# A change to a kernel

A Trainium2 kernel in raw Bass. Each change is traced through the code before it is run; then its result is given, and at the end why.

## The inputs

The reference program's inputs, by name, type and shape:

~~~text
L0_attn_a_hidden_states: float32 [8, 512, 256]
L0_attn_a_xp_mu: float32 [256]
L0_attn_a_xp_W1: float32 [160, 256]
L0_attn_a_xp_W2: float32 [256, 160]
L0_attn_a_x_bias: float32 [5, 256]
L0_attn_a_r_W: float32 [512, 256]
L0_attn_a_w_A: float32 [64, 256]
L0_attn_a_w_B: float32 [512, 64]
L0_attn_a_w_b: float32 [512]
L0_attn_a_k_W: float32 [512, 256]
L0_attn_a_v_W: float32 [256, 256]
L0_attn_a_g_A: float32 [64, 256]
L0_attn_a_g_B: float32 [256, 64]
L0_attn_a_g_b: float32 [256]
L0_attn_a_bonus: float32 [4, 128]
L0_attn_a_gn_w: float32 [256]
L0_attn_a_gn_b: float32 [256]
L0_attn_a_o_W: float32 [256, 256]
L0_attn_b_ln1_g: float32 [256]
L0_attn_b_ln1_b: float32 [256]
L0_attn_b_Wqkv: float32 [256, 768]
L0_attn_b_bqkv: float32 [768]
L0_attn_b_Wo: float32 [256, 256]
L0_attn_b_bo: float32 [256]
L0_attn_b_ln2_g: float32 [256]
L0_attn_b_ln2_b: float32 [256]
L0_attn_b_W1: float32 [256, 1024]
L0_attn_b_b1: float32 [1024]
L0_attn_b_W2: float32 [1024, 256]
L0_attn_b_b2: float32 [256]
L0_ffn_W_exp: float32 [256, 1024]
L0_ffn_b_exp: float32 [1024]
L0_ffn_up_weights: float32 [10, 512, 2, 2]
L0_ffn_up_bias: float32 [1024]
L0_ffn_down_weights: float32 [10, 512, 2, 2]
L0_ffn_W_con: float32 [1024, 256]
L0_ffn_b_con: float32 [256]
L0_ffn_down_bias: float32 [256]
~~~

## The kernel

This version passes the check below. Parts that the changes do not touch are left out, as marked.

~~~python
from contextlib import ExitStack
import numpy as np
import concourse.bass as bass
from concourse import mybir
F32 = mybir.dt.float32
F32R = mybir.dt.float32r
BF16 = mybir.dt.bfloat16
U16 = mybir.dt.uint16
ALU = mybir.AluOpType
ACT = mybir.ActivationFunctionType
AX_X = mybir.AxisListType.X
P = 128
B, T, D = 8, 512, 256
NT = T // P
NC = D // P
H, DK, DV = 4, 128, 64
LR = 64
NMIX, RMIX = 5, 32
NH, HD = 16, 16
HG = 4
NG = NH // HG
FF = 1024
NF = FF // P
# ... lines 24 to 29 left out
HT = T // 2
# ... lines 31 to 33 left out
PAIRS = H // 2
# ... lines 35 to 37 left out
for _name, _n in (("mu", NC), ("xbias", NMIX * NC), ("w_b", H), ("bonus", H), ("gn_w", NC), ("gn_b", NC),
                  ("ln1_g", NC), ("ln1_b", NC), ("ln2_g", NC), ("ln2_b", NC), ("bq", NG // 2), ("bk", NG // 2),
                  ("b1", NF), ("up_b", NF), ("minus_row", 2), ("gate_b", NC), ("low_rows", 1), ("high_rows", 1), ("value_bias", NG // 2)):
# ... lines 41 to 43 left out
def up(tag, hf, *ms):
    return [("up", tag, hf, m) for m in ms]
def dn(tag, t, *qs):
    return [("dn", tag, t, q) for q in qs]
def blend(*pairs):
    return [(kind, n, c) for n, c in pairs for kind in ("blend", "mix")]
# ... lines 50 to 58 stand in the diff
    o += level(7) + dn("M", 1, 0, 1) + [("kt", h) for h in range(H)] + dn("M", 1, 2, 3) + [("norm", "G", 1), ("xbg",)]
    o += [("s", 0), ("zt", "G", 0), ("s", 1), ("s", 2)] + up("G", 0, 0, 1)
    o += [("o", 0), ("norm", "N", 0), ("o", 1), ("norm", "N", 1), ("zt", "G", 1)] + up("G", 0, 2, 3) + up("G", 1, 0)
    o += [("ogt", c) for c in range(NC)] + up("G", 1, 1, 2)
    o += [("ao", 0), ("norm", "F", 0), ("ao", 1), ("norm", "F", 1), ("xbf",)] + up("G", 1, 3) + [("clear_maxes",)]
    o += dn("G", 0, 0, 1) + [("zt", "F", 0)] + dn("G", 0, 2, 3) + [("zt", "F", 1)] + up("F", 0, 0, 1, 2, 3)
    o += [("norm", "A", 0)] + up("F", 1, 0, 1) + [("norm", "A", 1), ("zt", "A", 0)] + up("F", 1, 2, 3)
    o += [("zt", "A", 1), ("delta",), ("mix0",)] + dn("F", 0, 0, 1, 2, 3) + [("norm", "B", 0), ("z2", 0)]
    o += dn("F", 1, 0, 1, 2, 3) + [("zt", "B", 0)] + dn("G", 1, 0)
    o += [("proj", 0, 0, 0), ("proj", 0, 1, 0)] + dn("G", 1, 1, 2) + [("norm", "B", 1), ("z2", 1)]
    o += [("rot", 0, 0, "low"), ("rot", 0, 1, "low"), ("fold", 0, 0, "low"), ("half", 0, 0, "low"), ("roundq", 0, "low"),
          ("fold", 0, 1, "low"), ("half", 0, 1, "low"), ("roundk", 0, "low"), ("zt", "B", 1)] + dn("G", 1, 3)
    def later(step):
        kind, *at = step
        return (kind in ("wo", "xbm", "xbg", "divide")
                or kind in ("zt", "up", "dn", "norm") and at[0] in "MG")
    def batch(step):
        return old if later(step) else new if ahead_of(step) else cur
    return [(batch(s), *s) for s in o if batch(s) is not None]
def attention_steps(b, new):
    def halves(t):
        return [("half", t, i, "all") for i in range(2)]
    x5 = {"A": [("x5", 1, 0), ("x5", 2, 0)], "B": [("x5", 1, 1), ("x5", 2, 1)],
          "C": [("x5", 3, 0), ("x5", 0, 0), ("x5", 4, 0)], "D": [("x5", 3, 1), ("x5", 0, 1), ("x5", 4, 1)]}
    blends = {name: blend(*[s[1:] for s in group]) for name, group in x5.items()}
    mixed = {name: x5[name] + blends[name] for name in x5}
    o = [("proj", 0, 0, 1), ("proj", 0, 1, 1), ("rot", 0, 0, "high"), ("rot", 0, 1, "high")]
    o += [("fold", 0, 0, "high"), ("half", 0, 0, "high"), ("roundq", 0, "high")]
    o += [("fold", 0, 1, "high"), ("half", 0, 1, "high"), ("roundk", 0, "high")]
    if new is None:
        o += [("S", 0, "c"), ("vb", 0), ("S", 0, "a"), ("clear_values",), ("xbo",)] + halves(1)
        o += [("roundq", 1, "all"), ("S", 0, "b"), ("vb", 1), ("turn", 0)]
        for t in range(NG):
            o += [("E", t, "a")]
            o += [("divide", t - 1)] if t >= 1 else []
            o += [("S", t + 1, "a")] if t + 1 < NG else []
            if t == 0:
                o += [("proj", 1, 0, 0), ("proj", 1, 0, 1), ("rot", 1, 0, "all")]
# ... lines 97 to 138 left out
    return (step[0] in ("xl", "delta", "mix0", "x5", "blend", "mix", "wa", "k", "v", "ga")
            or step[0] in ("norm", "zt") and step[1] == "A")
# ... lines 141 to 144 left out
def woven(main, extra):
    share = [{"k": 1.0, "v": 1.0, "ga": 1.0, "w": 1.0, "g": 1.0, "r": 1.0, "A": 0.3, "kt": 0.3}.get(s[1], 0.0)
             for s in main]
    o, done, at = [], 0.0, 0
    for part, step in zip(share, main):
        done += part
        upto = round(len(extra) * done / sum(share))
        o += [step] + extra[at:upto]
        at = upto
    return o
def behind(o, step, new):
    at = o.index(step) + 1
    return o[:at] + new + o[at:]
def folded_into(main):
    def moved(o, anchor, steps):
        return behind([s for s in o if s not in steps], anchor, steps)
    low_rank = [[(0, kind, n, c) for n in (3, 0, 4) for kind in kinds]
                for c in range(NC) for kinds in (("x5",), ("blend", "mix"))]
    main = moved(main, (0, "k", 0, 1), low_rank[0] + low_rank[1])
    main = moved(main, (0, "k", 1, 1), low_rank[2] + low_rank[3])
    start, end = main.index((0, "wa")) + 1, main.index((0, "s", 0))
    ups = high_steps("hu") + [(0, "upb")]
    o = main[:start] + [(0, "fin", 2), (0, "fin", 3)] + woven(main[start:end], ups + high_steps("hd")) + main[end:]
    for step, new in (((0, "mix0"), low_steps("up")), ((0, "ga", 1), low_steps("down")),
                      ((0, "s", 2), [(0, "biases")]), ((0, "norm", "N", 1), [(0, "tw", 0), (0, "tw", 1)]),
                      ((0, "ogt", NC - 1), [(0, "tw", 2), (0, "tw", 3)]),
                      ((0, "clear_maxes"), [(0, "fin", 0), (0, "fin", 1)])):
        o = behind(o, step, new)
    return o
def first_half(main, attention):
    if B == 1:
        return main + attention
    early = [(1, "xl", 0), (1, "xl", 1)] + [(1, "x5", 1, c) for c in range(NC)]
    early += [(1, kind, 1, c) for c in range(NC) for kind in ("blend", "mix")]
# ... lines 179 to 193 stand in the diff
def heads(lv, i):
    return (2 * i, 2 * i + 1) if lv < SMALL else (i,)
def psum_keys(step):
    b, kind, *at = step
    if kind in ("k", "v", "ga"):
        return [(b, kind, *at[:-1])] if at[-1] == 0 else []
    if kind in ("x5", "xl", "wa", "w", "r", "A", "kt", "s", "o", "ogt", "ao", "wo", "zt", "up", "vb",
                "turn"):
        return [step]
    if kind == "g":
        return [(b, kind, c) for c in range(NC)]
    if kind == "dn":
        return [(b, "dn", *at[0:2])] if at[2] == 0 else []
    if kind == "proj":
# ... lines 208 to 212 left out
    if kind == "tw":
        return [step]
# ... lines 215 to 221 left out
PART = {"low": slice(0, HT), "high": slice(HT, T), "all": slice(0, T)}
BLENDS = [[step[2:] for step in PROGRAM if step[0:2] == (b, "blend")] for b in range(B)]
def hybrid_kernel(nc, io, out):
    bank_of, use_of, held, uses, holder = {}, {}, {}, [0] * RING, [None] * RING
    for n, key in enumerate(key for step in PROGRAM for key in psum_keys(step)):
# ... lines 227 to 230 left out
    with ExitStack() as ctx:
# ... lines 232 to 242 left out
        def one(s):
            s.made += 1
            return s.h, 1
# ... lines 246 to 248 left out
        w2a = sb("w_mix2a", [P, D])
        w2b = sb("w_mix2b", [2 * RMIX, D])
        wr = sb("w_r", [P, NC, H * DK])
        wk = sb("w_k", [P, NC, H * DK])
        wv = sb("w_v", [P, NC, H * DV])
        wwa = sb("w_decay_a", [P, NC, LR])
        wwb = sb("w_decay_b", [2 * LR, H * DK])
        wga = sb("w_gate_a", [P, NC, LR])
        wgb = sb("w_gate_b", [2 * LR, D])
        wo = sb("w_mixer_out", [P, NC, D])
        wup = sb("w_up", [P, NC, FF])
        wdn = sb("w_down", [P, NF, D])
        w_attn = sb("w_attention", [P, 4, NC, D])
# ... lines 262 to 268 left out
        bias_f = sb("bias_ffn", [P, D])
        bias_o = sb("bias_attn_out", [P, D])
        bias_m = sb("bias_mlp", [P, D])
        ident = sb("ident", [P, P])
        masks = sb("masks", [P, 3 * P + SMALL * SUB], BF16)
        identb = masks[:, 0:P]
        future = masks[:, P:2 * P]
        future_t = masks[:, 2 * P:3 * P]
        lmask = masks[:, 3 * P:].rearrange("p (l k) -> p l k", l=SMALL)
# ... lines 278 to 284 stand in the diff
        delta = sb("delta", [P, NC, T])
        mix = sb("mix", [P, 4, NC, T])
        xl0 = sb("xl0", [P, T])
        xl1 = sb("xl1", [2 * RMIX, T])
        stats = sb("stats", [P, NT, 6])
        mv = sb("mean_var", [P, NT, 2])
        rstd = sb("rstd", [P, 3, NT])
        power = sb("eps_and_power", [P, 2, NT])
        big = sb("big", [P, 16, T])
        dec = sb("decay", [P, H, T])
        dtree = sb("decay_blocks", [P, H, T])
        wat = sb("wa_t", [2 * LR, HT])
        gat = sb("ga_t", [2 * LR, HT])
        v = sb("v", [P, NT, H * DV])
        scores = sb("scores_t", [P, H, NT, P])
        blocks = sb("score_blocks", [P, H * NT, SUB])
        state = sb("state", [P, NT - 1, H, DV])
        gate = sb("gate", [P, NC, T])
        rqk = sb("qk_rounded", [P, 2, 2, T], F32R)
        vaug = sb("v_ones", [P, NF // 2 * T])
        inv = sb("inverse_sums", [P, 2, T // 32])
        maxes = sb("maxes", [P, 2, NT, P])
        qf, qu, kg = big[:, 0:4], big[:, 4:8], big[:, 8:12]
        kt = dec[:, :, :].rearrange("p h (c k) -> p h c k", c=NT)
# ... lines 309 to 318 stand in the diff
        ogate = mix[:, 1]
        gtanh = mix[:, 2]
        sines, shuffled = dtree[:, 0, :], [dtree[:, 1, :], dtree[:, 2, :]]
        turned_sums, inverse = dtree[:, 0, :], dtree[:, 3, :]
        qh = mix[:, 1:3].rearrange("p a c t -> p (a c) t")
        osum = [big[:, t, :] for t in range(NG)]
        z2 = on
        nrm = v[:, :, :].rearrange("p t d -> p (t d)").rearrange("p (c t) -> p c t", c=NC)
        x_head = delta[:, :, :].rearrange("p c t -> p (c t)").rearrange("p (t d) -> p t d", t=NT)
        dblk, at = {0: dec[:, :, :]}, 0
        for lv in range(1, 8):
            n = T >> lv
            dblk[lv] = dtree[:, :, at:at + n]
            at += n
        banks = ctx.enter_context(nc.psum_tensor("ring", [P, RING, T], F32))
# ... lines 334 to 339 stand in the diff
        x_in = sem("x_loaded", 16)
        x_out = sem("x_stored", 16)
        head_in = sem("x_for_norm_loaded", 16)
        ao_ready = sem("x_with_mixer", 2)
        f_ready = sem("x_with_ffn", 2)
        y2_ready = sem("y_with_attention", 2)
        m_ready = sem("x_with_block", 2)
        g_ready = sem("x_done", 2)
        xbf_ready = sem("x_plus_ffn_bias", 1)
        xbo_ready = sem("z_plus_attn_bias", 1)
        xbm_ready = sem("x_plus_mlp_bias", 2)
        xbg_ready = sem("x_plus_last_bias", 1)
        xs_step = sem("xs_step", 1)
        lns = tagged("ln_steps", LAYERS, 2 * NT)
# ... lines 354 to 358 left out
        z_ready = tagged("z_ready", LAYERS, NT)
        z2_ready = sem("z2_ready", NT)
# ... lines 361 to 368 left out
        ew_ready = sem("exp_w_ready", 2 * H)
        dec_ready = sem("decay_ready", H)
        tree_ready = sem("tree_ready", 7)
        kg_ready = sem("k_ready", H)
        qf_ready = sem("q_ready", H)
        qu_ready = sem("q_bonus_ready", H)
        kg_level = sem("k_level", 7 * H)
        qf_level = sem("q_level", 7 * H)
# ... lines 377 to 382 left out
        kt_ready = sem("k_rows_ready", H)
        state_ready = sem("state_ready", NT - 1)
# ... lines 385 to 398 left out
        qm_ready = sem("q_shifted", NG)
        pt_ready = sem("p_ready", NH * 3)
        pt_used = sem("p_used", 3 * NG)
        osum_ready = sem("osum_ready", NG)
        turned_ready = sem("sums_turned", NG)
        inv_ready = sem("sums_inverted", NG)
        inv_spread = sem("inverse_sums_spread", NG)
        divided = sem("outputs_divided", NG)
        attn_ready = sem("outputs_joined", NG // 2)
        def count(s, b, k):
            return s.h, b * s.per + k
        def filled_count(key):
            return full[bank_of[key]].h, use_of[key] + 1
# ... lines 412 to 526 left out
        sync_loads = [
# ... lines 528 to 531 left out
            (factors["up"], dflt["low_up"], low_up_in),
# ... lines 533 to 538 left out
            (wr[:, :, :], chunked(dflt["wr"]), mixer_w_in), (wo[:, :, :], chunked(dflt["wo"]), mixer_w_in),
# ... lines 540 to 542 left out
        pool_loads = [
            (rope[:, :, :], dflt["rope"].rearrange("(a p) n -> p a n", p=P), attn_w_in),
            (bias_f[:, :], spread(dflt["b_con"]), attn_w_in), (down_b[:, :], spread(dflt["down_b"]), attn_w_in),
            (bias_o[:, :], spread(dflt["bo"]), attn_w_in), (bias_m[:, :], spread(dflt["b2"]), attn_w_in),
# ... lines 547 to 550 left out
        out_dram = out.rearrange("b (t p) d -> b p t d", p=P)
        @block.sync
        def _(sp):
            for dst, src, landed in sync_loads:
                sp.dma_start(dst, src).then_inc(landed.h, 16)
            for b in range(B):
                if b + 1 < B:
                    sp.wait_ge(*count(mixd_ready, b, NMIX * NC))
                    sp.dma_start(x_head, x_dram[b + 1]).then_inc(head_in.h, 16)
                if b == 0:
                    sp.wait_ge(low_ready.h, 2 * (LOW - 1))
                    for dst, name in ((wq_b, "wq_b"), (wk_b, "wk_b"), (wv_b, "wv_b"), (wo_b, "wo_b")):
                        sp.dma_start(dst, chunked(dflt[name])).then_inc(qkv_w_in.h, 16)
                    sp.wait_ge(wup_ready.h, 4)
                    sp.wait_ge(upb_ready.h, 1)
                    sp.dma_start(wm1, chunked(dflt["wm1"])).then_inc(mlp_w_in.h, 16)
                    sp.dma_start(wm2, chunked(dflt["wm2"])).then_inc(mlp_w_in.h, 16)
                if b + 1 < B:
                    sp.wait_ge(*count(f_ready, b, 2))
# ... lines 570 to 578 stand in the diff
            nc.gpsimd.memset(zt[:, :, 0:1], 0.0).then_inc(*one(consts))
            nc.gpsimd.memset(power[:, 0, :], EPS).then_inc(*one(consts))
            nc.gpsimd.memset(power[:, 1, :], -0.5).then_inc(*one(consts))
            nc.gpsimd.memset(scores[:, :, :, :], 0.0).then_inc(*one(consts))
            nc.gpsimd.memset(blocks[:, :, :], 0.0).then_inc(*one(consts))
# ... lines 584 to 587 left out
            def rsqrt(ready, var, dst, hf, step, step_n, done):
                pool.wait_ge(*ready)
                sl = slice(2 * hf, 2 * hf + 2)
                r = rstd[:, dst, sl]
                nc.gpsimd.tensor_tensor(r, var[:, sl], power[:, 0, sl], ALU.add).then_inc(*one(step))
# ... lines 593 to 596 left out
            def bank_full(key):
                return filled_count((b, *key))
            def plus(out_, a_, bias):
                return nc.gpsimd.tensor_tensor(out_, a_, bias[:, :].unsqueeze(1).to_broadcast([P, NT, D]),
                                               ALU.add)
            def norm(tag, hf):
                rsqrt(after(lns[tag], NT * (hf + 1)), mv[:, :, 1], 0, hf, rs_step[tag],
                      after(rs_step[tag], hf + 1), rs_ready[tag])
                if tag == "B":
                    rsqrt(after(lnb, 2 * hf + 2), rstd[:, 1, :], 2, hf, rb_step, after(rb_step, hf + 1), rb_ready)
            def mixed(n, c):
                pool.wait_ge(*after(mixd_ready, BLENDS[b].index((n, c)) + 1))
                dst = mix[:, MIX_SLOT[n], c, :]
                nc.gpsimd.tensor_tensor(dst, dst, zt[:, c, 1:T + 1], ALU.add).then_inc(*one(mix_ready))
            def differences():
                pool.wait_ge(*after(zt_ready["A"], 2))
                for c in range(NC):
                    nc.gpsimd.tensor_tensor(delta[:, c, :], zt[:, c, 0:T], zt[:, c, 1:T + 1],
                                            ALU.subtract).then_inc(*one(delta_ready))
            def tree():
                for lv in range(1, 8):
                    if lv == 1:
                        pool.wait_ge(*after(dec_ready, H))
# ... lines 620 to 624 left out
            def scaled_k(lv, i):
# ... lines 626 to 628 left out
                pool.wait_ge(*bank_full(("A", lv, i)))
                for h in heads(lv, i):
                    if lv > 1:
                        pool.wait_ge(*after(kg_level, (lv - 2) * H + h + 1))
# ... lines 633 to 641 left out
            def summed(u, i, part):
                n = ROTATIONS.index((u, i, part))
                cs = PART[part]
                pool.wait_ge(*after(qh_ready, n + 1))
                pool.wait_ge(*after(sh_ready, n + 1))
                nc.gpsimd.tensor_tensor(qh[:, 2 * u + i, cs], qh[:, 2 * u + i, cs], shuffled[n % 2][:, cs],
                                        ALU.add).then_inc(*one(qs_ready))
# ... lines 649 to 656 left out
            def divided_by(t):
# ... lines 658 to 661 left out
                if t % 2:
                    pool.wait_ge(*after(divided, t + 1))
                    nc.gpsimd.tensor_tensor(osum[t - 1], osum[t - 1], osum[t], ALU.add).then_inc(*one(attn_ready))
            def low_products(kind, i):
# ... lines 666 to 672 left out
                new = factors[kind][:, NF * (2 * n - 2):NF * (4 * n - 2)]
# ... lines 674 to 686 left out
            for b, kind, *at in PROGRAM:
                if kind == "norm":
                    norm(*at)
                elif kind == "biases":
                    pool.wait_ge(*loaded(attn_w_in))
                    nc.gpsimd.tensor_tensor(bias_f[:, :], bias_f[:, :], down_b[:, :], ALU.add).then_inc(*one(bias_f_ready))
                elif kind == "mix":
                    mixed(*at)
                elif kind == "delta":
# ... lines 696 to 700 left out
                elif kind == "tree":
                    tree()
                elif kind == "A" and at[0] >= 1:
# ... lines 704 to 712 left out
                elif kind == "divide":
                    divided_by(*at)
                elif kind == "xbf":
                    if b == 0:
                        pool.wait_ge(bias_f_ready.h, 1)
                    pool.wait_ge(*after(z_ready["F"], NT))
                    plus(xa[:, :, :], xa[:, :, :], bias_f).then_inc(*one(xbf_ready))
                elif kind == "xbo":
# ... lines 721 to 738 stand in the diff
                    else:
                        pool.wait_ge(low_ready.h, 2 * (LOW - 1))
# ... lines 741 to 747 stand in the diff
            act.wait_ge(*loaded(cols_in))
            def after(s, k):
                return count(s, b, k)
            def bank_full(key):
                return filled_count((b, *key))
            def bank(key):
                return ring[bank_of[(b, *key)]]
            def turned(tag, hf):
                key = ("zt", tag, hf)
                act.wait_ge(*bank_full(key))
                ps = bank(key)[:, :].rearrange("p (c t) -> p c t", c=NC)
                if tag in "MG":
                    dst = zty[:, :, hf * HT:(hf + 1) * HT]
                elif tag in "FB":
                    dst = nrm[:, :, hf * HT:(hf + 1) * HT]
                else:
                    dst = zt[:, :, 1 + hf * HT:1 + (hf + 1) * HT]
                if tag not in "MB":
                    ins = nc.scalar.activation(dst, ps, ACT.Copy)
                else:
                    scale, bias = ("ln1_g", "ln1_b") if tag == "B" else ("ln2_g", "ln2_b")
# ... lines 769 to 772 left out
            def evac(key, dst, done, func=ACT.Copy, rows=slice(0, P), n=T, **kw):
                act.wait_ge(*bank_full(key))
                nc.scalar.activation(dst, bank(key)[rows, 0:n], func, **kw).then_inc(*one(done))
            def decay(n):
                first, half = n // 2 * 2, slice(n % 2 * HT, (n % 2 + 1) * HT)
                act.wait_ge(*bank_full(("w", n)))
                for j in range(2):
                    nc.scalar.activation(dec[:, first + j, half], bank(("w", n))[:, j * HT:(j + 1) * HT], ACT.Exp,
                                         bias=col("w_b", first + j)).then_inc(*one(ew_ready))
                if n % 2:
                    act.wait_ge(*after(ew_ready, 2 * n + 2))
                    for j in range(2):
                        nc.scalar.activation(dec[:, first + j, :], dec[:, first + j, :], ACT.Exp,
# ... lines 786 to 791 left out
            def half(t, i, part):
                u, odd = t // 2, t % 2
                cs = PART[part]
                act.wait_ge(*after(qs_ready, (4 if u else 2 * (part != "low")) + i + 1))
                mask = col("high_rows" if odd else "low_rows")
                if i == 0:
                    ins = nc.scalar.activation(qp[:, t, cs], qh[:, 2 * u, cs], ACT.Copy, scale=mask)
                else:
                    ins = nc.scalar.activation(kp[:, t, cs], qh[:, 2 * u + 1, cs], ACT.Identity, scale=mask,
# ... lines 801 to 810 left out
            def k_rows(h):
                act.wait_ge(*bank_full(("kt", h)))
                nc.scalar.activation(kt[:, h, 0:NT - 1, :],
                                     bank(("kt", h))[:, 0:(NT - 1) * P].rearrange("p (c k) -> p c k", k=P),
                                     ACT.Copy).then_inc(*one(kt_ready))
            def hidden(tag, hf, m2):
                key = ("up", tag, hf, m2)
# ... lines 818 to 824 stand in the diff
            def twice_normed(hf):
                act.wait_ge(*after(rb_ready, hf + 1))
                for t in (2 * hf, 2 * hf + 1):
                    act.wait_ge(*after(z_ready["B"], t + 1))
                    nc.scalar.activation(z2[:, t, :], z[:, t, :], ACT.Copy,
                                         scale=rstd[:, 2, t:t + 1]).then_inc(*one(z2_ready))
            def exps(t, part):
                if t >= 1:
                    act.wait_ge(*after(pt_used, used_count(t - 1, part)))
                elif part == "c":
                    act.wait_ge(*after(xbo_ready, 1))
# ... lines 836 to 867 left out
            for b, kind, *at in PROGRAM:
# ... lines 869 to 898 left out
                elif kind == "g":
                    for i in range(2):
                        act.wait_ge(*bank_full(("g", i)))
                        cs = slice(i * HT, (i + 1) * HT)
# ... lines 903 to 933 left out
        def _(dve):
# ... lines 935 to 941 left out
            def stat(tag, hf, src):
                for t in (2 * hf, 2 * hf + 1):
                    nc.vector.bn_stats(stats[:, t, :], src(t)).then_inc(*one(lns[tag]))
                dve.wait_ge(*after(lns[tag], hf * NT + 2))
                for t in (2 * hf, 2 * hf + 1):
                    nc.vector.bn_aggr(mv[:, t, :], stats[:, t, :]).then_inc(*one(lns[tag]))
            def norm(tag, hf, src, dst):
                dve.wait_ge(*after(rs_ready[tag], hf + 1))
                for t in (2 * hf, 2 * hf + 1):
                    nc.vector.tensor_scalar(dst[:, t, :], src(t), mv[:, t, 0:1], rstd[:, 0, t:t + 1],
                                            ALU.subtract, ALU.mult).then_inc(*one(z_ready[tag]))
                if tag == "B":
                    sl = slice(2 * hf, 2 * hf + 2)
                    nc.vector.tensor_tensor(rstd[:, 1, sl], rstd[:, 0, sl], rstd[:, 0, sl],
                                            ALU.mult).then_inc(*one(lnb))
                    dve.wait_ge(*after(lnb, 2 * hf + 1))
                    nc.vector.tensor_tensor(rstd[:, 1, sl], rstd[:, 1, sl], mv[:, sl, 1],
                                            ALU.mult).then_inc(*one(lnb))
            def rows(tile):
                return lambda t: tile[:, t, :]
            def mixer_rows(t):
                return bank(("o", t // 2))[:, (t % 2) * D:(t % 2 + 1) * D]
            def add_back(key, t, res, dst, done):
                dve.wait_ge(*bank_full(key))
                nc.vector.tensor_tensor(dst[:, 2 * t:2 * t + 2, :].rearrange("p a b -> p (a b)"), bank(key)[:, :],
                                        res[:, 2 * t:2 * t + 2, :].rearrange("p a b -> p (a b)"),
                                        ALU.add).then_inc(*one(done))
            def first_mix():
                for c in range(NC):
                    dve.wait_ge(*after(delta_ready, c + 1))
                    nc.vector.scalar_tensor_tensor(out=mix[:, 3, c, :], in0=delta[:, c, :], scalar=col("mu", c),
                                                   in1=zt[:, c, 1:T + 1], op0=ALU.mult,
                                                   op1=ALU.add).then_inc(*one(mix0_ready))
            def blended(n, c):
# ... lines 976 to 982 left out
                nc.vector.scalar_tensor_tensor(out=mix[:, MIX_SLOT[n], c, :], in0=bank(key)[:, :],
                                               scalar=col("xbias", n * NC + c), in1=delta[:, c, :],
                                               op0=ALU.add, op1=ALU.mult).then_inc(*one(mixd_ready))
            def gates():
                for c in range(NC):
                    dve.wait_ge(*after(gt_ready, NC + c + 1))
                    dve.wait_ge(*after(gl_ready, NC + c + 1))
                    nc.vector.scalar_tensor_tensor(out=gate[:, c, :], in0=gtanh[:, c, :], scalar=1.0, in1=gate[:, c, :],
                                                   op0=ALU.add, op1=ALU.mult).then_inc(*one(gate_ready))
            def level(lv, i):
                s = LEVELS[lv]
                key = ("A", lv, i)
                if b == 0 and lv == 0 and i == 0:
                    dve.wait_ge(*loaded(masks_in))
                    dve.wait_ge(consts.h, N_CONSTS)
                if lv == 1:
                    dve.wait_ge(*after(dec_ready, heads(lv, i)[-1] + 1))
                if lv >= 2 and i == 0:
                    dve.wait_ge(*after(tree_ready, lv - 1))
                dve.wait_ge(*bank_full(key))
                if 1 <= lv < SMALL:
                    dve.wait_ge(*after(a_copied, copied_number(lv - 1, i)))
                if lv < SMALL:
                    n = PAIRS * NT
                    ins = nc.vector.copy_predicated(blocks[:, i * n:(i + 1) * n, :], lmask[:, lv, :].bitcast(U16).unsqueeze(1)
                                                    .to_broadcast([P, n, SUB]),
                                                    bank(key)[:, 0:n * SUB].rearrange("p (n k) -> p n k", k=SUB))
                else:
                    chunks = bank(key)[:, :].rearrange("p (c n) -> p c n", c=NT)
                    for a in range(0, P, 2 * s):
                        ins = nc.vector.tensor_copy(scores[a:a + s, i, :, a + s:a + 2 * s],
                                                    chunks[a:a + s, :, a + s:a + 2 * s])
                ins.then_inc(*one(a_copied))
                if lv >= 1:
                    for h in heads(lv, i):
                        if lv > 1:
                            dve.wait_ge(*after(qf_level, (lv - 2) * H + h + 1))
                        qv = qf[:, h, :].rearrange("p (m two s) -> p m two s", two=2, s=s)[:, :, 1, :]
                        dv = dblk[lv - 1][:, h, :].rearrange("p (m two) -> p m two", two=2)[:, :, 0]
                        nc.vector.tensor_tensor(qv, qv, dv.unsqueeze(2).to_broadcast([P, T // (2 * s), s]),
                                                ALU.mult).then_inc(*one(qf_level))
            def states(c):
# ... lines 1025 to 1028 left out
                if c == 0:
                    nc.vector.tensor_copy(state[:, 0, :, :].rearrange("p h v -> p (h v)"),
                                          bank(key)[:, 0:H * DV]).then_inc(*one(state_ready))
# ... lines 1032 to 1038 left out
            def with_mixer(t):
# ... lines 1040 to 1044 left out
                nc.vector.scalar_tensor_tensor(out=xv, in0=bank(key)[:, :], scalar=0.5, in1=xv, op0=ALU.mult,
                                               op1=ALU.add).then_inc(*one(ao_ready))
                dve.wait_ge(*after(ao_ready, t + 1))
                stat("F", t, rows(xa))
            def rotated(u, i, part):
                name, bias = (("q", "bq"), ("kk", "bk"))[i]
                n = ROTATIONS.index((u, i, part))
                cs = PART[part]
# ... lines 1053 to 1058 left out
                elif b >= 1:
                    dve.wait_ge(*count(inv_ready, b - 1, NG))
# ... lines 1061 to 1072 left out
            def row_max(t, rnd):
# ... lines 1074 to 1078 left out
                for first, last, gs in runs(b, t, rnd):
                    for g in gs:
                        dve.wait_ge(*bank_full(("S", t, rnd, g)))
                    for qt, lo, hi in max_parts[rnd]:
                        nc.vector.tensor_reduce(maxes[:, t % 2, qt, 32 * gs[0] + row:32 * gs[-1] + row + 1:32],
                                                banks[:, first:last, lo:hi], AX_X, ALU.max).then_inc(*one(maxs))
            def inverted(t):
# ... lines 1086 to 1103 left out
                if t == NG - 1:
                    dve.wait_ge(*after(inv_spread, NG))
                    nc.vector.tensor_tensor(osum[t], osum[t], inverse, ALU.mult).then_inc(*one(divided))
                    dve.wait_ge(*after(divided, NG))
                    nc.vector.tensor_tensor(osum[t - 1], osum[t - 1], osum[t], ALU.add).then_inc(*one(attn_ready))
            def shift(t):
                dve.wait_ge(*bank_full(("turn", t)))
                nc.vector.tensor_tensor(qp[:, t, :], bank(("turn", t))[:, :], qp[:, t, :],
                                        ALU.add).then_inc(*one(qm_ready))
            def high_stage_done(kind, i, t):
# ... lines 1114 to 1120 left out
                nc.vector.scalar_tensor_tensor(out=dst[:, t, 0:width], in0=src[:, t ^ (1 << st), 0:width],
                                               scalar=twiddles[:, mate, which, t, st:st + 1],
                                               in1=tmp_h[:, n % NTMP, 0:width], op0=ALU.mult,
                                               op1=ALU.add).then_inc(*one(high_ready))
# ... lines 1125 to 1130 left out
            def up_biases():
                dve.wait_ge(high_ready.h, N_HIGH)
                for m in range(NF):
                    ins = nc.vector.tensor_tensor(upb[:, m:m + 1], w_raw[:, m, D:UW], col("up_b", m), ALU.add)
                ins.then_inc(*one(upb_ready))
            def attention_bias():
                dve.wait_ge(*loaded(attn_w_in))
                dve.wait_ge(*filled_count((0, "x5", 3, 1)))
                for c in range(NG // 2):
                    ins = nc.vector.tensor_scalar(bias_rows[:, c, :], ident[:, :], 0.0, col("value_bias", c),
                                                  ALU.mult, ALU.add)
                ins.then_inc(*one(value_rows))
                dve.wait_ge(bias_mm.h, 1)
                nc.vector.tensor_tensor(bias_o[:, :], obank[0][:, 0:D], bias_o[:, :], ALU.add).then_inc(*one(bias_o_ready))
            for b, kind, *at in PROGRAM:
# ... lines 1146 to 1159 left out
                elif kind == "A":
                    level(*at)
                elif kind == "s":
                    states(*at)
                elif kind == "o":
                    dve.wait_ge(*bank_full(("o", *at)))
                    stat("N", at[0], mixer_rows)
                elif kind == "ao":
                    with_mixer(*at)
# ... lines 1169 to 1177 stand in the diff
                        if t == 0:
                            dve.wait_ge(*after(xbf_ready, 1))
                            if b >= 1:
                                dve.wait_ge(*count(xbg_ready, b - 1, 1))
                        add_back(("dn", tag, t), t, xa, x, f_ready)
                        dve.wait_ge(*after(f_ready, t + 1))
# ... lines 1184 to 1196 stand in the diff
                        if b >= 1:
                            dve.wait_ge(*count(head_in, b - 1, 16))
                            dve.wait_ge(*filled_count((b - 1, "zt", "F", 1)))
                        else:
                            dve.wait_ge(*after(x_in, 16))
                        src = rows(x_head if b >= 1 else xa)
                        stat("A", hf, src)
                        norm("A", hf, src, zx)
                    elif tag == "N":
                        norm("N", hf, mixer_rows, on)
# ... lines 1207 to 1213 stand in the diff
                    rotated(*at)
                elif kind == "S":
                    row_max(*at)
                elif kind == "turn":
                    shift(*at)
                elif kind == "divide":
                    inverted(*at)
        @block.tensor
        def _(pe):
            mm = nc.tensor.matmul
# ... lines 1224 to 1226 left out
            def bank_full(key):
                return filled_count((b, *key))
# ... lines 1229 to 1241 left out
            def turn(tag, hf, src, ready):
                ps = take(("zt", tag, hf))
                for a in range(2):
                    t = 2 * hf + a
                    pe.wait_ge(*after(ready, t + 1))
                    for c in range(NC):
                        ins = nc.tensor.transpose(ps[:, c * HT + a * P:c * HT + (a + 1) * P],
                                                  src[:, t, c * P:(c + 1) * P], ident[:, :])
                ins.then_inc(*filled(("zt", tag, hf)))
# ... lines 1251 to 1264 left out
            def from_halves(keys, w, src, first):
                ps = [take(key) for key in keys]
                for n in range(2):
                    for half, key in enumerate(keys):
                        r, m = slice(half * LR, (half + 1) * LR), first + n
                        ins = mm(ps[half][:, n * HT:(n + 1) * HT], w[r, m * P:(m + 1) * P], src[r, :], start=True,
# ... lines 1271 to 1273 left out
            def last_mix_rows():
                ps = take(("xl", 1))
                for c in range(NC):
                    for i in range(2):
                        ins = mm(ps[(i + 1) * RMIX:(i + 2) * RMIX, 0:HT], w1[:, c, P:P + RMIX],
                                 mix[:, 3, c, i * HT:(i + 1) * HT], start=(c == 0), stop=(c == NC - 1))
                ins.then_inc(*filled(("xl", 1)))
            def dense_rows(key, src, w, nk, parts=range(2)):
                ps = take(key) if parts[0] == 0 else bank(key)
                for t in parts:
                    tok = (2 * key[-1] + t) * P
                    for c in range(nk):
                        ins = mm(ps[:, t * D:(t + 1) * D], src(c)[:, tok:tok + P], w[:, c, :],
# ... lines 1287 to 1289 left out
            def up(tag, hf, m2):
                wu = wm1 if tag == "M" else wup
                src = zty if tag in "MG" else nrm
                if m2 == 0:
                    pe.wait_ge(*after(zt_ready[tag], hf + 1))
                ps = take(("up", tag, hf, m2))
                for a in range(2):
                    m = 2 * m2 + a
                    for c in range(NC):
                        ins = mm(ps[:, a * HT:(a + 1) * HT], wu[:, c, m * P:(m + 1) * P],
                                 src[:, c, hf * HT:(hf + 1) * HT], start=(c == 0), stop=(c == NC - 1))
                ins.then_inc(*filled(("up", tag, hf, m2)))
            def down(tag, t, q):
                wd = wm2 if tag == "M" else wdn
                key = ("dn", tag, t)
                if q < 2:
                    pe.wait_ge(*after(gelu_ready[tag], t * (NF // 2) + (q + 1) * (NF // 4)))
                if q == 0:
# ... lines 1308 to 1316 stand in the diff
            def low_rank(n, c):
                pe.wait_ge(*after(xl_ready, 1 if n < 4 else 3))
                ps = take(("x5", n, c))
                if n < 4:
                    ins = mm(ps[:, :], w2a[32 * n:32 * n + 32, c * P:(c + 1) * P], xl0[32 * n:32 * n + 32, :],
                             start=True, stop=True)
                else:
                    ins = mm(ps[:, :], w2b[RMIX:2 * RMIX, c * P:(c + 1) * P], xl1[RMIX:2 * RMIX, :],
# ... lines 1325 to 1329 left out
            def level(lv, i):
                s, q = LEVELS[lv], qu if lv == 0 else qf
                for h in heads(lv, i):
                    if lv == 0:
                        pe.wait_ge(*after(kg_ready, h + 1))
                        pe.wait_ge(*after(qu_ready, h + 1))
                    if lv == 1:
                        pe.wait_ge(*after(qf_ready, h + 1))
                    if lv >= 2:
                        pe.wait_ge(*after(kg_level, (lv - 2) * H + h + 1))
                        pe.wait_ge(*after(qf_level, (lv - 2) * H + h + 1))
                    if h == heads(lv, i)[0]:
                        ps = take(("A", lv, i))
                    for c in range(NT):
                        for a in range(0, P, SUB if lv < SMALL else 2 * s):
                            at = c * P + a
                            if lv < SMALL:
                                n, w = (h % 2 * NT + c) * SUB, SUB - s if s >= 8 else SUB
                                ins = mm(ps[a:a + w, n + SUB - w:n + SUB], kg[:, h, at:at + w],
                                         q[:, h, at + SUB - w:at + SUB], start=True, stop=True)
                            else:
                                for r in range(0, s, SUB):
                                    ins = mm(ps[a + r:a + r + SUB, at + s:at + 2 * s], kg[:, h, at + r:at + r + SUB],
                                             q[:, h, at + s:at + 2 * s], start=True, stop=True)
                ins.then_inc(*filled(("A", lv, i)))
            def k_rows(h):
                pe.wait_ge(*after(kg_level, 6 * H + h + 1))
# ... lines 1357 to 1371 left out
            def mixer_out(t):
                if t == 0:
                    pe.wait_ge(*after(a_copied, A_TOTAL))
                    pe.wait_ge(*after(placed, 1))
                    pe.wait_ge(*after(qf_level, 7 * H))
# ... lines 1377 to 1397 left out
            def projected(u, i, hf):
# ... lines 1399 to 1403 left out
                tok = slice(hf * HT, (hf + 1) * HT)
                pe.wait_ge(*after(zt_ready["B"], hf + 1))
# ... lines 1406 to 1504 left out
            for b, kind, *at in PROGRAM:
# ... lines 1506 to 1579 left out
                elif kind == "vb":
                    pe.wait_ge(*after(zt_ready["B"], at[0] + 1))
# ... lines 1582 to 1590 left out
                elif kind == "wo":
                    pe.wait_ge(*after(attn_ready, NG // 2))
# ... lines 1593 to 1596 left out
def layouts(i):
# ... lines 1598 to 1601 left out
    A, Bk, Fn = "L0_attn_a_", "L0_attn_b_", "L0_ffn_"
# ... lines 1603 to 1648 left out
    def low_factors(w, down):
        rows, tile = np.arange(P)[:, None, None], np.arange(NF)[None, :, None] * P
# ... lines 1651 to 1692 left out
~~~

## The check

Each version is built for the chip and then run in the instruction-level simulator with its race detector on. The run must end, and the outputs must be finite and agree with the reference within bounds. A version can fail by a data race, a semaphore race, a deadlock, NaN or inf, wrong values, a read of memory that it has not written, or a refusal by the build. The simulator fills memory that was never written with NaN and refuses most reads of bytes that still belong to an earlier tile.

## Change 1, to the kernel above

~~~diff
--- before.py
+++ after.py
@@ -50,9 +50,11 @@
 def merged_steps(cur, old, new):
     def level(lv):
         return [("A", lv, i) for i in range(PAIRS if lv < SMALL else H)]
-    o = [("divide", 3)] + [("w", h) for h in range(H)] + [("g",), ("wo", 0), ("wo", 1), ("norm", "M", 0), ("r", 0),
-                                                         ("r", 1), ("norm", "M", 1), ("r", 2), ("r", 3), ("tree",)]
-    o += level(0) + level(1) + [("zt", "M", 0), ("zt", "M", 1)] + up("M", 0, 0, 1)
+    o = [("divide", 3)] + [("w", h) for h in range(H)] + [("g",), ("r", 0), ("wo", 0), ("wo", 1), ("norm", "M", 0),
+                                                         ("r", 1), ("r", 2), ("norm", "M", 1), ("tree",), ("A", 0, 0),
+                                                         ("r", 3), ("A", 1, 0), ("zt", "M", 0), ("A", 0, 1),
+                                                         ("zt", "M", 1), ("A", 1, 1)]
+    o += up("M", 0, 0, 1)
     o += level(2) + up("M", 0, 2, 3) + level(3) + [("xbm", 0)] + up("M", 1, 0, 1) + level(4) + [("xbm", 1)]
     o += up("M", 1, 2, 3)
     o += level(5) + dn("M", 0, 0, 1) + [("place",)] + level(6) + dn("M", 0, 2, 3) + [("norm", "G", 0)]
@@ -179,15 +181,26 @@
     o = behind(main + [s for s in attention if s not in early], (0, "zt", "B", 0), early[0:1])
     o = behind(o, (0, "proj", 0, 1, 0), early[1:2])
     return behind(o, (0, "zt", "B", 1), early[2:])
+def last_mixer(main):
+    o = [s for s in main if s[0:3] != (B - 2, "dn", "G")]
+    first = dn("G", 0, 0, 1, 2, 3)
+    for at, new in ((("zt", "B", 0), first[0:1]), (("proj", 0, 1, 0), first[1:3]), (("zt", "B", 1), first[3:])):
+        o = behind(o, (B - 1, *at), [(B - 2, *step) for step in new])
+    return o
+def kept_back(end):
+    second = [(B - 2, *step) for step in dn("G", 1, 0, 1, 2, 3)]
+    return behind(behind(end, (B - 1, "divide", NG - 1), second[0:3]), (B - 1, "norm", "M", 1), second[3:])
 def whole_program():
     ahead = [step for step in merged_steps(None, None, 0) + attention_steps(-1, 0) if step[0] == 0]
     first = merged_steps(0, None, 1 if B > 1 else None)
     until = first.index((0, "zt", "F", 0))
     o = folded_into(ahead + first[0:until]) + first_half(first[until:], attention_steps(0, 1 if B > 1 else None))
-    for b in range(1, B):
-        new = b + 1 if b + 1 < B else None
-        o += merged_steps(b, b - 1, new) + attention_steps(b, new)
-    return o + merged_steps(None, B - 1, None)
+    for b in range(1, B - 1):
+        o += merged_steps(b, b - 1, b + 1) + attention_steps(b, b + 1)
+    end = merged_steps(None, B - 1, None)
+    if B == 1:
+        return o + end
+    return o + last_mixer(merged_steps(B - 1, B - 2, None)) + attention_steps(B - 1, None) + kept_back(end)
 ROUNDS = "abc"
 LAYERS = "AMGNFB"
 PROGRAM = whole_program()
@@ -278,7 +291,7 @@
         rope = sb("rope", [P, 2, T])
         twiddles = sb("high_twiddles", [P, 3, 2, NF, STAGES - LOW])
         xzb = sb("x_z_xb", [P, 3, NT, D])
-        x, z, xb = xzb[:, 0], xzb[:, 1], xzb[:, 2]
+        x, z, xb_all = xzb[:, 0], xzb[:, 1], xzb[:, 2]
         down_b = sb("down_bias", [P, D])
         xa = sb("x_in", [P, NT, D])
         zt = sb("z_t", [P, NC, T + 1])
@@ -309,10 +322,16 @@
         zx = gate[:, :, :].rearrange("p c t -> p (c t)").rearrange("p (t d) -> p t d", t=NT)
         zty = maxes[:, :, :, :].rearrange("p a t k -> p a (t k)")
         values = vaug[:, 0:NT * NH * 24].rearrange("p (m s e) -> p m s e", s=3, e=HD)
-        def gelu(tag, m):
+        xb_last = delta[:, :, :].rearrange("p c t -> p (c t)").rearrange("p (t d) -> p t d", t=NT)
+        def xb(b):
+            return xb_last if 0 < b == B - 1 else xb_all
+        def gelu(b, tag, m, hf):
+            cs = slice(hf * HT, (hf + 1) * HT)
             if tag == "F":
-                return big[:, m, :]
-            return big[:, 12 + m, :] if m < 4 else vaug[:, (m - 4) * T:(m - 3) * T]
+                return big[:, m, cs]
+            if tag == "G" and hf == 1 and b == B - 2:
+                return big[:, 8 + m // 2, m % 2 * HT:(m % 2 + 1) * HT]
+            return big[:, 12 + m, cs] if m < 4 else vaug[:, (m - 4) * T + hf * HT:(m - 4) * T + (hf + 1) * HT]
         qp, kp = big[:, 0:4], big[:, 4:8]
         pt = {"a": dec[:, :, :], "b": big[:, 12:16], "c": z[:, :, :]}
         on = mix[:, 0].rearrange("p c t -> p (c t)").rearrange("p (t d) -> p t d", t=NT)
@@ -334,6 +353,8 @@
         ring = [banks[:, i, :] for i in range(RING)]
         obank = [ctx.enter_context(nc.psum_tensor(f"attn_out{i}", [P, T], F32))[:, :] for i in range(1)]
         def copied_number(lv, i):
+            if lv < 2:
+                return 2 * i + lv + 1
             return PAIRS * lv + i + 1 if lv < SMALL else PAIRS * SMALL + (lv - SMALL) * H + i + 1
         A_TOTAL = copied_number(len(LEVELS) - 1, H - 1)
         full = [sem(f"bank_full{i}") for i in range(RING)]
@@ -570,9 +591,9 @@
                     sp.dma_start(xa[:, :, :], x_dram[b + 1]).then_inc(x_in.h, 16)
                 if b >= 1:
                     sp.wait_ge(*count(g_ready, b - 1, 2))
-                    sp.dma_start(out_dram[b - 1], xb[:, :, :]).then_inc(x_out.h, 16)
+                    sp.dma_start(out_dram[b - 1], xb(b - 1)[:, :, :]).then_inc(x_out.h, 16)
             sp.wait_ge(*count(g_ready, B - 1, 2))
-            sp.dma_start(out_dram[B - 1], xb[:, :, :]).then_inc(x_out.h, 16)
+            sp.dma_start(out_dram[B - 1], xb(B - 1)[:, :, :]).then_inc(x_out.h, 16)
             sp.wait_ge(x_out.h, 16 * B)
         @block.gpsimd
         def _(pool):
@@ -721,18 +742,18 @@
                     if b == 0:
                         pool.wait_ge(bias_o_ready.h, 1)
                     pool.wait_ge(*after(z_ready["B"], NT))
-                    if b >= 1:
+                    if 1 <= b < B - 1:
                         pool.wait_ge(*count(x_out, b - 1, 16))
-                    plus(xb[:, :, :], z[:, :, :], bias_o).then_inc(*one(xbo_ready))
+                    plus(xb(b)[:, :, :], z[:, :, :], bias_o).then_inc(*one(xbo_ready))
                     plus(x[:, :, :], x[:, :, :], bias_m).then_inc(*one(xs_step))
                 elif kind == "xbm":
                     pool.wait_ge(*after(z_ready["M"], NT))
                     pool.wait_ge(*after(xs_step, 1))
                     ts = slice(2 * at[0], 2 * at[0] + 2)
-                    nc.gpsimd.tensor_tensor(xb[:, ts, :], x[:, ts, :], xb[:, ts, :], ALU.add).then_inc(*one(xbm_ready))
+                    nc.gpsimd.tensor_tensor(xb(b)[:, ts, :], x[:, ts, :], xb(b)[:, ts, :], ALU.add).then_inc(*one(xbm_ready))
                 elif kind == "xbg":
                     pool.wait_ge(*after(m_ready, 2))
-                    plus(xb[:, :, :], x[:, :, :], bias_f).then_inc(*one(xbg_ready))
+                    plus(xb(b)[:, :, :], x[:, :, :], bias_f).then_inc(*one(xbg_ready))
                 elif kind == "clear_maxes":
                     if b >= 1:
                         pool.wait_ge(*filled_count((b - 1, "up", "G", 1, NF // 2 - 1)))
@@ -741,7 +762,7 @@
                     nc.gpsimd.memset(maxes[:, :, :, :], 0.0).then_inc(*one(clear_maxes))
                 elif kind == "clear_values":
                     if b >= 1:
-                        pool.wait_ge(*filled_count((b - 1, "dn", "G", 1)))
+                        pool.wait_ge(*filled_count((b - 1, "dn", "G", 1 if b < B - 1 else 0)))
                     nc.gpsimd.memset(values[:, :, 1, :], 1.0).then_inc(*one(clear_values))
         @block.scalar
         def _(act):
@@ -818,7 +839,7 @@
                 act.wait_ge(*bank_full(key))
                 for a in range(2):
                     m = 2 * m2 + a
-                    ins = nc.scalar.activation(gelu(tag, m)[:, hf * HT:(hf + 1) * HT],
+                    ins = nc.scalar.activation(gelu(b, tag, m, hf),
                                                bank(key)[:, a * HT:(a + 1) * HT], ACT.Gelu,
                                                bias=col("b1", m) if tag == "M" else upb[:, m:m + 1])
                 ins.then_inc(*one(gelu_ready[tag]))
@@ -1169,9 +1190,9 @@
                 elif kind == "wo":
                     if at[0] == 0:
                         dve.wait_ge(*after(xbo_ready, 1))
-                    add_back(("wo", *at), at[0], xb, xb, y2_ready)
+                    add_back(("wo", *at), at[0], xb(b), xb(b), y2_ready)
                     dve.wait_ge(*after(y2_ready, at[0] + 1))
-                    stat("M", at[0], rows(xb))
+                    stat("M", at[0], rows(xb(b)))
                 elif kind == "dn" and at[2] == 3:
                     tag, t = at[0], at[1]
                     if tag == "F":
@@ -1184,13 +1205,13 @@
                         stat("B", t, rows(x))
                     elif tag == "M":
                         dve.wait_ge(*after(xbm_ready, t + 1))
-                        add_back(("dn", tag, t), t, xb, x, m_ready)
+                        add_back(("dn", tag, t), t, xb(b), x, m_ready)
                         dve.wait_ge(*after(m_ready, t + 1))
                         stat("G", t, rows(x))
                     else:
                         if t == 0:
                             dve.wait_ge(*after(xbg_ready, 1))
-                        add_back(("dn", tag, t), t, xb, xb, g_ready)
+                        add_back(("dn", tag, t), t, xb(b), xb(b), g_ready)
                 elif kind == "norm":
                     tag, hf = at
                     if tag == "A":
@@ -1207,7 +1228,7 @@
                     elif tag == "F":
                         norm("F", hf, rows(xa), zx)
                     elif tag == "M":
-                        norm("M", hf, rows(xb), z)
+                        norm("M", hf, rows(xb(b)), z)
                     else:
                         norm(tag, hf, rows(x), z)
                 elif kind == "rot":
@@ -1308,9 +1329,8 @@
                     take(key)
                 ps = bank(key)
                 a = q // 2
-                tok = (2 * t + a) * P
                 for m in range(q % 2 * (NF // 2), (q % 2 + 1) * (NF // 2)):
-                    ins = mm(ps[:, a * D:(a + 1) * D], gelu(tag, m)[:, tok:tok + P], wd[:, m, :], start=(m == 0),
+                    ins = mm(ps[:, a * D:(a + 1) * D], gelu(b, tag, m, t)[:, a * P:(a + 1) * P], wd[:, m, :], start=(m == 0),
                              stop=(m == NF - 1))
                 if q == 3:
                     ins.then_inc(*filled(key))
~~~

### Trace

**Step 1. The hunks in order.**
- `merged_steps`: `("r", 0)` moves ahead of `wo`. r1 to r3, `norm M`, `zt M` and levels 0 and 1 are interleaved.
- `last_mixer`, `kept_back`, `whole_program`: batch 6's `dn G` steps move into batch 7's schedule and the tail.
- `xb` becomes a function: batch 7 uses `xb_last`, a view of `delta`; the others use `xb_all`.
- `gelu(b, tag, m, hf)`: batch 6, tag G, hf 1 goes to `big[:, 8 + m // 2]`.
- `copied_number`: new numbers for lv < 2.
- Output DMAs, `xbo`, `xbm`, `xbg`: use `xb(b)`; the `x_out` wait in `xbo` goes for b = 7.
- `clear_values`: waits on `dn G 0` for b = 7.
- ACT `hidden`, DVE `wo`/`dn`/`norm M`, PE `down`: new views.

**Step 2. Does `copied_number` match the new order?** The level order is A(0,0), A(1,0), A(0,1), A(1,1). `2 * i + lv + 1` gives 1, 2, 3, 4. Level 2 gives 2·2+0+1 = 5 and then 6. Level 1, i = 1 waits for copy 3, which is A(0,1); level 2 waits for 2 and 4. Each is the copy just made on that pair's `blocks`. `A_TOTAL` does not change.

**Step 3. Do the other level counters hold?** `kg_level` and `qf_level` index (lv-2)·H+h+1. The lv 1 trips still visit heads 0,1 then 2,3, so counts 1 to 4 keep their heads. A(0,1) reads `kg` and `qu` of heads 2,3, while A(1,0)'s updates touch `kg` and `qf` of heads 0,1. r3 stands before A(0,1) on PE, and r1 before A(0,0), so the ready waits can be met.

**Step 4. Is `delta` free as batch 7's `xb`?** Delta holds `x_head` for batch 7, then its differences. The readers are `first_mix` and `blended` on DVE. Those are `ahead_of` steps, done among batch 6's steps. `xbo` of batch 7 waits `z_ready["B"]`, which DVE increments after them in its FIFO. The SP load into `x_head` is under `if b + 1 < B`, so none comes at b = 7. The missing `x_out` wait guarded `xb_all`, which `xbo` no longer writes at b = 7.

**Step 5. Do the outputs keep their order?** For batch 6, `xbg` writes `xb_all`, `dn G` t = 0 adds rows 0,1 and t = 1 adds rows 2,3. SP at b = 7 waits for `g_ready` = 6·2+2 = 14, reached only by the kept-back t = 1 step. Batch 7's adds bring 15 and 16 and use `delta`. The last wait is `x_out` 128, all eight stores at 16 each, so both in-flight stores are covered.

**Step 6. Is `big[:, 8:12]` free for batch 6's G hf 1?** m = 0 gives slot 8, columns 0:256; m = 7 gives slot 11, columns 256:512, so no two overlap. These slots are `kg`. Batch 7's `kg` is last read by the levels and `kt`, all ahead of `up G 1` on PE. ACT waits `bank_full` of that `up`, and the Trainium skill's TensorE page states that matmuls complete in program order. In attention, `qp`/`kp` take 0:8 and `pt["b"]` takes 12:16. No batch 8 `k` writes 8:12. The reads in `down` use the same function.

**Step 7. Do the values clear and the split accumulation hold?** Batch 6's hf 0 still sits in `vaug`, and `clear_values` waits for `dn G 0` to fill. Its q3 comes right after `zt B 1`, before that clear. The kept-back bank is taken after `divide 3`, and only `wo 0` and `wo 1` take banks before q3. DVE reaches it after `norm M 1`, so no cycle appears. The ring assignment lines are left out.

**Step 8. What does r0 ahead of `wo` touch?** `osum = [big[:, t, :] for t in range(NG)]`, and `qf = big[:, 0:4]`. The joins leave the attention output in `osum[0]` (t = 1) and `osum[2]` (t = 3):
`nc.vector.tensor_tensor(osum[t - 1], osum[t - 1], osum[t], ALU.add)` for t = 3, and the same on `nc.gpsimd` for t = 1.
PE's `wo` waits `attn_ready` of NG // 2 and then consumes these joined outputs. Head 0 of `qf` is `big[:, 0]`, the bytes of `osum[0]`.

**Step 9. Which line orders the `qf` write behind the `wo` read?** Before the change PE ran `wo 0`, `wo 1`, `r 0`. A full bank for r0 therefore implied that both `wo` products had finished reading `osum`. Now PE runs `r 0`, `wo 0`, `wo 1`. Take b = 1: r0 fills its bank while PE may next stall on `attn_ready`, which needs the last DVE join. The r0 evacuation can write `big[:, 0]` as soon as that bank is full, before `wo 0` has read batch 0's `osum[0]`.
If DVE does the evacuation, its `divide 3` is behind it, but its `wo 0` step, which waits for the bank, comes afterwards. PE's read stays unordered. If ACT does it, not even the join orders it.

**Step 10. Could another line close this?** The evacuation of r, PE's `r` lines and the `src` passed for `wo` are left out. The diff adds no wait for `wo` at r. None of the printed waits supplies the edge: `qf_ready` is an increment of the write, and `xbo_ready` concerns `xb`. An explicit wait among the left-out lines would have been redundant in the old order, but cannot be excluded. For r1 to r3 the old implication survives, since they follow both `wo` steps on PE.

**Step 11. Does batch 0 meet it?** Batch 0's merged steps have `old` None, so `wo` is dropped. The first trip exposed is b = 1, and it repeats through b = 7. In the tail `r` is dropped, so no hazard arises there.

**Step 12. Weighing.** The delta alias, the gelu relocation, the copy numbering and the output counts close on printed lines. The lost edge between `wo`'s read of `osum[0]` and r0's write of `qf[:, 0]` has no printed line to close it. It would be met first at b = 1, and the race detector would report it before any value comparison. The forecast is a data race on `big`, with real doubt because the evacuation lines are not visible.

Verdict before the run: it fails with a data race (chance of passing: 39 in 100).

### Result

The version failed with a data race.

~~~text
RaceCondition: Single-core race (core 0)
WRITE(big) without proper synchronization with prior op READ(big) which is PE instruction #1129, but this WRITE is only synchronized with PE instructions through #1128.
Prior Instruction I-10388 :  PE Matmult wait:S[exp_w_ready]>=10 out=[dt.float32@ring_set+512:[[3584, 128], [1, 256]]] in=[dt.float32@w_attention_set+1536:[[2048, 128], [1, 256]], dt.float32@big_set:[[8192, 128], [1, 128]]] start_tensor_calc=True stop_tensor_calc=False tile_size=(128, 128) tile_position=(0, 0) 
Current Instruction I-2513 : ACT Activation out=[dt.float32@big_set:[[8192, 128], [1, 512]]] in=[dt.float32@ring_set:[[3584, 128], [1, 512]], 0, 1, 0] func=ActivationFunctionType.Copy  update:S[q_ready]++1
~~~

## Trying a fix

Steps 8 to 11 found it: PE #1129 is the first `wo 0` matmul reading `big` at offset 0, and #1128 ends r0. ACT's `q_ready` Copy overwrites it. ACT needs a wait for `wo 1`; its `g` step precedes r0 and keeps the new order.

~~~diff
--- before.py
+++ after.py
@@ -919,4 +919,6 @@
                     evac(("ga",), gat[:, :], ga_ready, ACT.Tanh, n=HT)
                 elif kind == "g":
+                    if b >= 1:
+                        act.wait_ge(*filled_count((b - 1, "wo", 1)))
                     for i in range(2):
                         act.wait_ge(*bank_full(("g", i)))
~~~

ACT cannot reach r0's Copy before both `wo` products have read `osum`, at every b from 1 to 7. The new risk is a cycle: if `wo 1` took a bank released by `g`, ACT and PE would wait for each other. `wo 0` waits for `exp_w_ready` 10, so `wo 1` likely takes the bank of `w 1`, released before `g`. A hidden second fault in the last batches remains possible. Chance of passing: 77 in 100.

The patched version passed the check.

The run confirms that an ACT wait for `wo 1` of the previous batch, placed ahead of r0's Copy, removes the reported race, and that ACT and PE form no cycle; the patched version was not run on a chip. The try's bank for `wo 1` remains a guess at left-out lines. The patch cures the fault but orders more than needed: both `g` evacuations, which precede r0's, give up their overlap with `wo`.

## Why change 1 failed

The rule is that a write over bytes that PE still has to read must be ordered after that read, by a wait on PE's progress at or past it or through a chain of waits that leads back to such a point; by itself a full bank vouches only for the products issued up to the one that filled it. The need for synchronization is in the message, and the aliasing of `osum[0]` and `qf` head 0 is in the code.

Before the change `("wo", 1)` preceded `("r", 0)` on PE, so r0's full bank supplied that order.

A chip could be harmed too (not run): the Trainium skill's architecture overview calls unsynchronized concurrent access to one memory a real hazard, and ACT could overwrite the attention output before PE reads it.

The trace in hindsight. Steps 8, 9 and 11 hold and decided the case.

Step 4 is false in "The readers are `first_mix` and `blended` on DVE": `stat("A", hf, src)` and `norm("A", hf, src, zx)` also read those bytes as `x_head`. They are on DVE too, so its conclusion stands.

Steps 9 and 10 rested on left-out lines for the evacuating engine, the `wo` source and a possible extra wait. The first result settles these: ACT writes, PE reads `big` at offset 0, and no wait orders them. Step 7 left the ring assignment unseen; the patched version keeps the kept-back steps and passed.

To carry over. When a schedule edit moves a PE product ahead of another, check whether the full-bank signal of the moved product was also what proved that the other's SBUF reads had finished, and whether its evacuation writes an alias of those bytes.
